# A change to a kernel

A Trainium2 kernel in raw Bass for eight cores. Each change is traced through the code before it is run; then its result is given, and at the end why.

## The inputs

From the reference program:

~~~python
kernel_name = 'mk_perceiver_d1_seqx_r2_bfb7d6'
~~~

The reference program's inputs, by name, type and shape, before any split over the cores:

~~~text
x: float32 [16, 64, 512]
ctx_768: float32 [16, 512, 384]
L0_xattn_Wq: float32 [512, 512]
L0_xattn_bq: float32 [512]
L0_xattn_Wk: float32 [384, 512]
L0_xattn_bk: float32 [512]
L0_xattn_Wv: float32 [384, 512]
L0_xattn_bv: float32 [512]
L0_xattn_Wo: float32 [512, 512]
L0_xattn_bo: float32 [512]
L0_attn_w_qkv: float32 [512, 3072]
L0_attn_w_out: float32 [1024, 512]
L0_attn_b_out: float32 [512]
L0_attn_ln_gamma: float32 [512]
L0_attn_ln_beta: float32 [512]
L0_ffn_W_fc: float32 [2048, 512]
L0_ffn_b_fc: float32 [2048]
L0_ffn_A_fc: float32 [16, 512]
L0_ffn_B_fc: float32 [2048, 16]
L0_ffn_W_proj: float32 [512, 2048]
L0_ffn_b_proj: float32 [512]
L0_ffn_A_proj: float32 [16, 2048]
L0_ffn_B_proj: float32 [512, 16]
~~~

## The kernel

This version passes the check below. Parts that the changes do not touch are left out, as marked.

~~~python
from contextlib import ExitStack
import numpy as np
import concourse.bass as bass
from concourse import mybir
from concourse.alu_op_type import AluOpType as ALU
ACT = mybir.ActivationFunctionType
F32 = mybir.dt.float32
F32R = mybir.dt.float32r
I32 = mybir.dt.int32
X, XY = mybir.AxisListType.X, mybir.AxisListType.XY
MAX = bass.bass_isa.ReduceOp.max
CORES = 8
P = 128
DMA = 16
BANK = 512
SBUF_FROM, SBUF_TO = 16512, 229144
B, Q, S, D, C = 2, 64, 512, 512, 384
TOK = B * Q
DC, CC, SC = D // P, C // P, S // P
HEADS, LHEADS, DH = 16, 32, 32
PAIRS = HEADS // 2
INNER = LHEADS * DH
G = INNER // P
F = 2048
FT = F // P
R = 16
LR = 32
SCALE = DH ** -0.5
CLAMP = 10000.0
REST = 1792
RESTS = 14
RING = 6
BY_VECTOR = (0, 6, 10)
VW = DH + 1
BY_SCALAR = 10
NANS = B * PAIRS + RESTS - len(BY_VECTOR)
QMAX = 127.0
MAGIC = 1.5 * 2.0 ** 23
LORA = 2.0
NORM_EPS = (1e-5, 1e-5, 1e-6, 1e-5)
PIECES = (4, 5, 0, 1, 2, 3)
class Arena:
    def __init__(self, nc, at, to):
        self.nc, self.at, self.to = nc, at, to
    def place(self, name, shape, dtype=F32):
        size = 4 * int(np.prod(shape[1:]))
        t = self.nc.alloc_sbuf_tensor_at(name, shape, dtype, offset=self.at)
        self.last = self.at
        self.at += -(-size // 32) * 32
        assert self.at <= self.to, (name, self.at, self.to)
        return t
    def over(self, name, shape, dtype):
        return self.nc.alloc_sbuf_tensor_at(name, shape, dtype, offset=self.last)
def perceiver(nc, a, out):
    with ExitStack() as st:
        def sem(name):
            return st.enter_context(nc.semaphore(name))
        pairs = [st.enter_context(nc.psum_tensor(f"banks{i}", [P, 2, BANK], F32)) for i in range(4)]
        keep = Arena(nc, SBUF_FROM, SBUF_TO)
        place = keep.place
        resid = place("resid", [P, D])
        ident = place("ident", [P, P])
        ones = place("ones", [P, P])
        xn = place("xn", [P, D])
        outs = keep.over("outs", [P, B, D // 2], F32)
        xnT = place("xnT", [P, DC, TOK])
        bo_rows = place("bo_rows", [P, D])
        col_biases = place("col_biases", [P, 3, DC])
        bq, bk, bv = (col_biases[:, i, :] for i in range(3))
# ... lines 70 to 76 left out
        bounds = [place(f"bounds{i}", [P, 1]) for i in range(2)]
        rawmax = [place(f"rawmax{i}", [P, 1]) for i in range(2)]
        negmax = [place(f"negmax{i}", [P, 1]) for i in range(2)]
        rsum = place("rsum", [P, 4])
        rowmax = [place(f"rowmax{i}", [P, 2, 4]) for i in range(2)]
        rowsum = [place(f"rowsum{i}", [P, 4, 2]) for i in range(2)]
        absmax = place("absmax", [P, 2, 4])
# ... lines 84 to 88 left out
        wq, wo, wqkv = place("wq", [P, DC, D]), place("wo", [P, DC, D]), place("wqkv", [P, 6, DC, BANK])
# ... lines 90 to 123 left out
        work_to = SBUF_TO
        cross = Arena(nc, work_at, work_to)
        keys[0] = cross.place("keys0", [P, PAIRS, S], F32R)
        vals = [cross.place(f"vals{b}", [P, SC, HEADS, VW]) for b in range(B)]
        qT = cross.place("qT", [P, DC, TOK])
        at = cross.over("at", [P, DC, B, Q], F32)
        q_high, q_low = (cross.place(n, [P, PAIRS, B, 2 * Q], F32R) for n in ("q_high", "q_low"))
        probs = [cross.place(f"probs{i}", [P, S]) for i in range(2)]
        probsT = [cross.place(f"probsT{i}", [P, S]) for i in range(2)]
        wv_raw = cross.place("wv_raw", [P, CC, D])
        latent = Arena(nc, work_at, work_to)
        wout = latent.place("wout", [P, G, D])
# ... lines 136 to 142 left out
        U, S_ps, T_ps, O_ps = ([pair[:, i, :] for i in range(2)] for pair in pairs)
# ... lines 144 to 153 left out
        ident_ready, ones_set, consts_set = sem("ident_ready"), sem("ones_set"), sem("consts_set")
# ... lines 155 to 157 left out
        q_ready, bq_scaled, q_biased, q_is_high, q_spread = sem("q_ready"), sem("bq_scaled"), sem("q_biased"), sem("q_is_high"), sem("q_spread")
        unit_ready, k_high, k_low, v_ready = sem("unit_ready"), sem("k_high"), sem("k_low"), sem("v_ready")
        scores_ready, rawmax_ready, max_ready, exp_done, clamped = (sem(n) for n in ("scores_ready", "rawmax_ready", "max_ready", "exp_done", "clamped"))
        turned, pv_ready, sum_inverted, out_taken = (sem(n) for n in ("turned", "pv_ready", "sum_inverted", "out_taken"))
        copied_by_dve, copied_by_act = sem("copied_by_dve"), sem("copied_by_act")
        nan_step, nan_summed = sem("nan_step"), sem("nan_summed")
        uniform_summed, uniform_copied, uniform_turned, uniform_ready, outs_turned, at_biased, at_ready = (sem(n) for n in ("uniform_summed", "uniform_copied", "uniform_turned", "uniform_ready", "outs_turned", "at_biased", "at_ready"))
        y_ready, x_biased, x_ready, beta_added = sem("y_ready"), sem("x_biased"), sem("x_ready"), sem("beta_added")
        piece_ready, piece_copied, lvals_zeroed, lvals_ready = sem("piece_ready"), sem("piece_copied"), sem("lvals_zeroed"), sem("lvals_ready")
        lscores_ready, lmax_ready, shifted, lexp_done = (sem(n) for n in ("lscores_ready", "lmax_ready", "shifted", "lexp_done"))
# ... lines 168 to 178 left out
        UNITS = [(kind, b, u) for b in range(B) for kind in ("keys", "values") for u in range(DC)]
        BESIDE = {0: [6], 1: [7], **{n: [n + 6] for n in range(2, 10)}}
        SEEN_BESIDE_BY_ACT = {1: (2,), 2: (3,), 3: (4,), 4: (5,), 6: (8,), 7: (9,), 8: (12,), 9: (13,)}
        SEEN_BESIDE_BY_DVE = {0: 0, 6: 6, 8: 10}
        WK_PARTS = slice(0, P), slice(P, 2 * P), slice(2 * P, D)
        def own(e):
            return slice(64 * e, 64 * e + 64)
        def unit_bank(w):
            return (U + S_ps)[w] if w < DC else U[w % 2]
        def used_up(w):
            kind, b, u = UNITS[w]
            return (k_low, 2 * (4 * b + u + 1)) if kind == "keys" else (v_ready, 4 * b + u + 1)
        def seen(i):
            pairs_before = sum(i >= v for v in BY_VECTOR)
            if any(i in (v, v + 1) for v in BY_VECTOR):
                return seen_by_dve, pairs_before
            return seen_by_act, i + 1 - 2 * pairs_before
        def turned_copied(n):
            return (copied_by_dve, n + 1) if n < BY_SCALAR else (copied_by_act, n + 1 - BY_SCALAR)
        def output_half(i):
            return slice((1 - i) * D // 2, (2 - i) * D // 2)
        def by_chunk(ap):
            return ap.rearrange("p (c n) -> p c n", c=4)
        def turned_norm(half):
            return norm_banks[half][:, 0:2 * P].rearrange("p (c n) -> p c n", c=2)
        def latent_values(k, b, e):
            to = lvals[b][64 * e:64 * e + 64, 8 * k:8 * k + 8, e, :]
            return to, S_ps[k][64 * b:64 * b + 64, :].rearrange("p (j e d) -> p j e d", j=8, e=2)[:, :, e, :]
        def octet(o):
            return lprobs[:, 4 * (o // 2):4 * (o // 2) + 4, 2 * (o % 2):2 * (o % 2) + 2, :]
        def queries(r):
            return qT[32 * r:32 * r + 32].rearrange("p c (b q) -> p c b q", b=B)
        def placed_queries(t, r, at_rows):
            by_half = t[32 * at_rows:32 * at_rows + 32].rearrange("p (c i) b n -> p c i b n", i=2)
            return by_half[:, :, r // 2, :, (r % 2) * Q:(r % 2 + 1) * Q]
        def high_queries(r, at_rows):
            return placed_queries(q_high, r, at_rows)
        def low_queries(r):
            return placed_queries(q_low, r, r)
        @block.sync
        def _(sp):
            sp.dma_start(wk_raw[:, :, WK_PARTS[0]], a["wk"][:, :, WK_PARTS[0]]).then_inc(wk_loaded[0], DMA)
            for c in range(CC):
                sp.dma_start(ctx_raw[0][:, c, :], a["ctx"][:, 0, c, :]).then_inc(ctx0_loaded[c], DMA)
            for i in (1, 2):
                sp.dma_start(wk_raw[:, :, WK_PARTS[i]], a["wk"][:, :, WK_PARTS[i]]).then_inc(wk_loaded[i], DMA)
            sp.dma_start(resid[:], a["x"]).then_inc(x_loaded, DMA)
            sp.dma_start(col_biases[:], a["col_biases"]).then_inc(cols_loaded, DMA)
            sp.dma_start(wv_raw[:], a["wv"]).then_inc(wv_loaded, DMA)
            sp.dma_start(wq[:], a["wq"]).then_inc(wq_loaded, DMA)
            sp.dma_start(ctx_raw[1][:], a["ctx"][:, 1]).then_inc(ctx1_loaded, DMA)
            for i in range(RESTS):
# ... lines 231 to 233 left out
                if i == 8:
                    sp.dma_start(wo[:], a["wo"]).then_inc(wo_loaded, DMA)
                    sp.dma_start(bo_rows[:], a["bo"].partition_broadcast(P)).then_inc(bo_loaded, DMA)
            for piece, last in zip(PIECES, (9, 9, 11, 12, 13, 13)):
# ... lines 238 to 241 left out
            sp.wait_ge(q_ready, 1)
            sp.dma_start(bout_row[:], a["b_out"].unsqueeze(0)).then_inc(rows_loaded, DMA)
            for n, t in (("gamma", gamma_rows), ("beta", beta_rows), ("b_proj", bproj_rows)):
                sp.dma_start(t[:], a[n].partition_broadcast(P)).then_inc(rows_loaded, DMA)
            sp.dma_start(aT_raw[:], a["aT"]).then_inc(lora_loaded, DMA)
            sp.wait_ge(unit_ready, len(UNITS))
            for i in range(4):
                sp.dma_start(wfc_raw[:, i, :], a["wfc"][:, i, :]).then_inc(wfc_loaded[i], DMA)
            sp.wait_ge(scores_ready, B * PAIRS)
            for i in range(4):
                sp.dma_start(wpj_raw[:, 4 * i:4 * i + 4, 0:D], a["wpj"][:, 4 * i:4 * i + 4, :]).then_inc(wpj_loaded[i], DMA)
# ... lines 253 to 262 left out
        def _(pool):
            pool.memset(ident[:], 0.0).then_inc(ident_ready, 1)
            pool.wait_ge(ident_ready, 1)
            pool.affine_select(out=ident[:], in_=ident[:], compare_op=ALU.not_equal, fill=1.0, base=0,
                               pattern=[[-1, P]], channel_multiplier=1).then_inc(ident_ready, 1)
            pool.memset(q_high[:].bitcast(F32), 0.0).then_inc(consts_set, 1)
            pool.memset(q_low[:].bitcast(F32), 0.0).then_inc(consts_set, 1)
            pool.memset(power[:], -0.5).then_inc(consts_set, 1)
            pool.memset(lowest[:], -CLAMP).then_inc(consts_set, 1)
            for b in range(B):
                pool.memset(vals[b][:, :, :, DH:VW], 1.0).then_inc(consts_set, 1)
            pool.wait_ge(consts_set, 6)
            def invert_deviation(k):
                pool.wait_ge(eps_added, k + 1)
                pool.tensor_tensor(rstd[:], variance[:], power[:], ALU.pow).then_inc(rstd_ready, 1)
            invert_deviation(0)
            pool.wait_ge(bo_loaded, DMA)
            pool.wait_ge(xn_ready, 2)
            pool.tensor_tensor(resid[:], resid[:], bo_rows[:], ALU.add).then_inc(x_biased, 1)
            invert_deviation(1)
            pool.wait_ge(pv_ready, B * PAIRS)
            for b in range(B):
                pool.memset(lvals[b][:], 0.0).then_inc(lvals_zeroed, 1)
            pool.wait_ge(xn_ready, 4)
            pool.wait_ge(rows_loaded, 4 * DMA)
            pool.tensor_tensor(resid[:], resid[:], beta_rows[:], ALU.add).then_inc(beta_added, 1)
            def whole_max(w):
                pool.wait_ge(wmax_ready, w + 1)
                pool.partition_all_reduce(allmax[:, w:w + 1], wmax[:, w:w + 1], P, MAX).then_inc(allmax_ready, 1)
            whole_max(0)
            whole_max(1)
            def low_rows(t, raw, k):
                rows, cols = slice(2 * LR, 3 * LR), slice(k * BANK, (k + 1) * BANK)
                pool.tensor_tensor(t[rows, cols], raw[rows, cols], t[rows, cols].bitcast(F32), ALU.subtract).then_inc(b_low, 1)
            pool.wait_ge(allmax_ready, 2)
            for k in range(F // BANK):
                pool.wait_ge(b_high, k // 2 + 1)
                low_rows(b_fc, bfc_raw, k)
            pool.wait_ge(b_low, F // BANK)
            invert_deviation(2)
            invert_deviation(3)
            pool.wait_ge(xn_ready, 6)
            pool.tensor_tensor(resid[:], resid[:], bproj_rows[:], ALU.add).then_inc(beta_added, 1)
            pool.wait_ge(beta_added, 2)
            pool.wait_ge(b_high, 3)
            low_rows(b_pj, bpj_raw, 0)
        @block.scalar
        def _(act):
            def see_rest(i):
                k = seen(i)[1]
                act.wait_ge(rest_loaded[(i + 2) % RING], (i // RING + 1) * DMA)
                act.activation(rest[(i + 2) % RING][:], rest[(i + 2) % RING][:], ACT.Copy, scale=0.0,
                               accum_out=nansum[:, B * PAIRS + k - 1:B * PAIRS + k]).then_inc(seen_by_act, 1)
            def unit(w):
                kind, b, u = UNITS[w]
                act.wait_ge(unit_ready, w + 1)
                if kind == "keys":
                    for e in range(2):
                        act.activation(keys[b][own(e), 2 * u + e, :], unit_bank(w)[own(e), :], ACT.Identity, bias=bk[own(e), u:u + 1]).then_inc(k_high, 1)
                else:
                    act.copy(vals[b][:, u, :, 0:DH], unit_bank(w)[:].rearrange("p (h d) -> p h d", h=HEADS)).then_inc(v_ready, 1)
            def take_norm(k):
                for half in range(2):
                    act.wait_ge(xn_turned, 2 * k + half + 1)
                    act.copy(xnT[:, 2 * half:2 * half + 2, :], turned_norm(half)).then_inc(xnT_ready, 1)
            def exponentials(n):
                act.wait_ge(max_ready, n + 1)
                if n >= 2:
                    act.wait_ge(turned, n - 1)
                act.activation(bounds[n % 2][:], lowest[:], ACT.Exp, bias=negmax[n % 2][:])
                act.activation(probs[n % 2][:], S_ps[n % 2][:], ACT.Exp, bias=negmax[n % 2][:],
                               accum_out=nansum[:, n:n + 1]).then_inc(exp_done, 1)
            def high_keys_weights(part):
                act.wait_ge(wk_loaded[part], DMA)
                act.copy(wkh[:, :, WK_PARTS[part]], wk_raw[:, :, WK_PARTS[part]]).then_inc(wk_high, 1)
            high_keys_weights(0)
            for c in range(CC):
# ... lines 340 to 348 left out
            act.wait_ge(wv_loaded, DMA)
            act.copy(wvh[:], wv_raw[:]).then_inc(wv_high, 1)
            act.wait_ge(q_ready, 1)
            act.wait_ge(bq_scaled, 1)
            for m in range(DC):
                act.activation(qT[:, m, :], T_ps[0][:, m * P:(m + 1) * P], ACT.Identity, bias=bqs[:, m:m + 1], scale=SCALE).then_inc(q_biased, 1)
            act.wait_ge(q_biased, DC)
            act.wait_ge(consts_set, 6)
            for r in range(4):
                act.copy(high_queries(r, r), queries(r)).then_inc(q_is_high, 1)
                if r == 1:
                    unit(3)
# ... lines 361 to 363 left out
                act.activation(cth[1][:, c, :], ctx_raw[1][:, c, :], ACT.Copy, accum_out=ctxsum[:, c, 1:2]).then_inc(ctx_high, 1)
            def copy_turned(n):
                act.wait_ge(turned, n + 1)
                act.wait_ge(pv_ready, n - 1)
                act.copy(probsT[n % 2][:], T_ps[n % 2][:]).then_inc(copied_by_act, 1)
            unit(5)
            for n in range(B * PAIRS):
                exponentials(n)
# ... lines 372 to 379 left out
            act.wait_ge(y_ready, 2)
            act.copy(ones_row[:], ones[0:1, :]).then_inc(bout_split, 1)
            act.copy(bout_high[:], bout_row[:]).then_inc(bout_split, 1)
            take_norm(1)
            def piece(k):
                act.wait_ge(piece_ready, k + 1)
                i = (0, 2, 1, 3)[k]
                act.copy(qkT[:, 4 * i:4 * i + 4, :], by_chunk((S_ps + T_ps)[k][:])).then_inc(piece_copied, 1)
            def values(k):
                act.wait_ge(piece_ready, 5 + k)
                act.wait_ge(lvals_zeroed, B)
                for e in range(2):
                    to, bank = latent_values(k, 0, e)
                    act.copy(to, bank).then_inc(lvals_ready, 1)
            def lexp(o):
                act.wait_ge(shifted, o + 1)
                heads = octet(o).rearrange("p g r k -> p g (r k)")
                act.activation(heads, heads, ACT.Exp, scale=SCALE).then_inc(lexp_done, 1)
            def copy_lturned(o):
                act.wait_ge(lturned, o + 1)
                act.copy(lprobsT[:, 4 * o:4 * o + 4, :], by_chunk(T_ps[o % 2][:])).then_inc(lturned_copied, 1)
            def take_louts(half):
                act.wait_ge(lpv_ready, 2 * half + 2)
                act.copy(louts[:, 4 * half:4 * half + 4, :], by_chunk(S_ps[half][:])).then_inc(louts_ready, 1)
            def fc_round(i):
                act.activation(wfc_raw[:, i, :], wfc_raw[:, i, :], ACT.Copy, scale=winv[:, 0:1], bias=MAGIC).then_inc(fc_rounded, 1)
            def pj_round(i):
                act.activation(wpj_raw[:, 4 * i:4 * i + 4, 0:D], wpj_raw[:, 4 * i:4 * i + 4, 0:D], ACT.Copy, scale=winv[:, 1:2], bias=MAGIC).then_inc(pj_rounded, 1)
# ... lines 408 to 443 left out
            def gelu(k):
                act.wait_ge(h_ready, k + 1)
                act.activation(h_rows[:, k * BANK:(k + 1) * BANK], (U + S_ps)[k][:], ACT.Gelu, scale=hscale[:]).then_inc(gelu_done, 1)
            def high(k):
                act.wait_ge(h_turned, k + 1)
                act.copy(h_high[:, 4 * k:4 * k + 4, :], by_chunk((T_ps + U)[k][:])).then_inc(h_is_high, 1)
# ... lines 450 to 456 left out
        def _(dve):
            def half_statistics(src, half):
                dve.bn_stats(stats[:, half, :], src).then_inc(half_seen, 1)
            def moments_of_halves(k):
                dve.wait_ge(half_seen, 2 * k + 2)
                dve.bn_aggr(moments[:], stats[:]).then_inc(moments_ready, 1)
                dve.wait_ge(moments_ready, k + 1)
                dve.tensor_scalar(variance[:], moments[:, 1:2], NORM_EPS[k], None, ALU.add).then_inc(eps_added, 1)
            def statistics(k):
                for half in range(2):
                    half_statistics(resid[:, half * D // 2:(half + 1) * D // 2], half)
                moments_of_halves(k)
                dve.wait_ge(rstd_ready, k + 1)
            def normalise():
                for half in range(2):
                    cols = slice(half * D // 2, (half + 1) * D // 2)
                    dve.tensor_scalar(xn[:, cols], resid[:, cols], moments[:, 0:1], rstd[:], ALU.subtract, ALU.mult).then_inc(xn_ready, 1)
            def low(dst, raw, high, done):
                dve.tensor_tensor(dst, raw, high.bitcast(F32), ALU.subtract).then_inc(done, 1)
            def unit(w):
                kind, b, u = UNITS[w]
                if kind == "keys":
                    dve.wait_ge(k_high, 2 * (4 * b + u + 1))
                    for e in range(2):
                        dve.scalar_tensor_tensor(keys[b][own(1 - e), 2 * u + e, :], unit_bank(w)[own(e), :], bk[own(e), u:u + 1],
                                                 keys[b][own(e), 2 * u + e, :].bitcast(F32), ALU.add, ALU.subtract).then_inc(k_low, 1)
            def see_rest(i):
                first, second = rest[(i + 2) % RING], rest[(i + 3) % RING]
                k = seen(i)[1]
                for n in (i, i + 1):
                    dve.wait_ge(rest_loaded[(n + 2) % RING], (n // RING + 1) * DMA)
                at_k = NANS - len(BY_VECTOR) + k - 1
                dve.scalar_tensor_tensor(first[:], first[:], 0.0, second[:], ALU.mult, ALU.mult, accum_out=nansum[:, at_k:at_k + 1]).then_inc(seen_by_dve, 1)
            dve.memset(ones[:], 1.0).then_inc(ones_set, 1)
            def low_keys_weights(part):
                dve.wait_ge(wk_high, part + 1)
                low(wkl[:, :, WK_PARTS[part]], wk_raw[:, :, WK_PARTS[part]], wkh[:, :, WK_PARTS[part]], wk_low)
            low_keys_weights(0)
# ... lines 495 to 502 left out
            dve.wait_ge(cols_loaded, DMA)
            dve.tensor_scalar(bqs[:], bq, SCALE, None, ALU.mult).then_inc(bq_scaled, 1)
            unit(0)
            unit(1)
# ... lines 507 to 522 left out
            def clamp(n):
                dve.wait_ge(exp_done, n + 1)
                dve.tensor_scalar(probs[n % 2][:], probs[n % 2][:], 1.0, bounds[n % 2][:], ALU.min, ALU.max).then_inc(clamped, 1)
            def copy_turned(n):
                dve.wait_ge(turned, n + 1)
                if n >= 2:
                    dve.wait_ge(pv_ready, n - 1)
                dve.tensor_copy(probsT[n % 2][:], T_ps[n % 2][:]).then_inc(copied_by_dve, 1)
            def take_outputs(g):
                b, half = g // 2, g % 2
                dve.wait_ge(pv_ready, 4 * g + 4)
                o = O_ps[g % 2][:, 0:8 * VW].rearrange("p (j e d) -> p j e d", j=4, e=2)
                dve.reciprocal(rsum[:], o[:, :, 0, DH]).then_inc(sum_inverted, 1)
                dve.wait_ge(sum_inverted, g + 1)
                for e in range(2):
                    rows = slice(64 * e, 64 * e + 64)
                    dst = outs[rows, b, half * P:(half + 1) * P].rearrange("p (h e) -> p h e", h=4)
                    dve.tensor_tensor(dst, o[rows, :, e, 0:DH], rsum[rows].unsqueeze(2).to_broadcast((64, 4, DH)), ALU.mult).then_inc(out_taken, 1)
            def bias_outputs(g):
                b, half = g // 2, g % 2
                chunks = slice(2 * half, 2 * half + 2)
                dve.wait_ge(outs_turned, g + 1)
                dve.tensor_tensor(at[:, chunks, b, :], U[b][:, half * P:(half + 1) * P].rearrange("p (k q) -> p k q", k=2),
                                  bv[:, chunks].unsqueeze(2).to_broadcast((P, 2, Q)), ALU.add).then_inc(at_biased, 1)
            def choose(chunks, batches):
                shape = (P, chunks.stop - chunks.start, batches.stop - batches.start, Q)
                dve.copy_predicated(at[:, chunks, batches], T_ps[0][:, 0:1].bitcast(I32).unsqueeze(1).unsqueeze(2).to_broadcast(shape),
                                    uniform[:, chunks, batches].unsqueeze(3).to_broadcast(shape)).then_inc(at_ready, 1)
            N = B * PAIRS
            maximum(0)
            for n in range(N):
# ... lines 554 to 560 left out
                if n == 0:
                    dve.wait_ge(ctx_high, 2 * CC)
                    low(ctl[1][:], ctx_raw[1][:], cth[1][:], ctx_low)
                    dve.tensor_scalar(ctxmean[:], ctxsum[:], 1.0 / S, None, ALU.mult).then_inc(mean_ready, 1)
                if n in SEEN_BESIDE_BY_DVE:
                    see_rest(SEEN_BESIDE_BY_DVE[n])
                if n % 4 == 2 and n > 4:
                    take_outputs(n // 4 - 1)
                if n == 12:
                    dve.wait_ge(uniform_summed, 1)
                    dve.tensor_copy(uniform_rows[:], U[0][0:B, :]).then_inc(uniform_copied, 1)
                if n == 14:
                    bias_outputs(0)
                    bias_outputs(1)
                    dve.wait_ge(uniform_turned, 1)
                    dve.tensor_tensor(uniform[:], U[0][:, DC * Q:DC * Q + DC * B].rearrange("p (k b) -> p k b", k=DC), bv.unsqueeze(2).to_broadcast((P, DC, B)), ALU.add).then_inc(uniform_ready, 1)
            dve.wait_ge(exp_done, N)
            dve.wait_ge(seen_by_act, RESTS - 2 * len(BY_VECTOR))
            dve.wait_ge(seen_by_dve, len(BY_VECTOR))
            dve.tensor_tensor(isnan[:], nansum[:], nansum[:], ALU.not_equal).then_inc(nan_step, 1)
            dve.wait_ge(nan_step, 1)
            dve.tensor_reduce(anynan[:], isnan[:], X, ALU.max).then_inc(nan_step, 1)
            bias_outputs(2)
            dve.wait_ge(nan_summed, 1)
            dve.wait_ge(uniform_ready, 1)
            dve.wait_ge(at_biased, 3)
            choose(slice(0, 2), slice(0, 2))
            choose(slice(2, 4), slice(0, 1))
            take_outputs(3)
            bias_outputs(3)
            dve.wait_ge(at_biased, 4)
            choose(slice(2, 4), slice(1, 2))
            dve.wait_ge(x_biased, 1)
            for half in range(2):
                cols = slice(half * D // 2, (half + 1) * D // 2)
                dve.wait_ge(y_ready, half + 1)
                dve.tensor_tensor(resid[:, cols], y_banks[half][:, 0:D // 2], resid[:, cols], ALU.add).then_inc(x_ready, 1)
                dve.wait_ge(x_ready, half + 1)
                half_statistics(resid[:, cols], half)
# ... lines 600 to 604 left out
            def lmaximum(o):
                dve.wait_ge(lscores_ready, o + 1)
                s = lscore_banks[o % 2].rearrange("p r (g k) -> p r g k", g=G)[:, :, 4 * (o // 2):4 * (o // 2) + 4, :]
                dve.tensor_reduce(rowmax[o % 2][:], s, X, ALU.max).then_inc(lmax_ready, 1)
                dve.wait_ge(lmax_ready, o + 1)
                dve.tensor_tensor(octet(o).rearrange("p g r k -> p r g k"), s, rowmax[o % 2][:].unsqueeze(3).to_broadcast((P, 2, 4, Q)), ALU.subtract).then_inc(shifted, 1)
            def lnormalise(o):
                dve.wait_ge(lexp_done, o + 1)
                dve.tensor_reduce(rowsum[o % 2][:], octet(o), X, ALU.add).then_inc(lsum_step, 1)
                dve.wait_ge(lsum_step, 2 * o + 1)
                dve.reciprocal(rowsum[o % 2][:], rowsum[o % 2][:]).then_inc(lsum_step, 1)
                dve.wait_ge(lsum_step, 2 * o + 2)
                dve.tensor_tensor(octet(o), octet(o), rowsum[o % 2][:].unsqueeze(3).to_broadcast((P, 4, 2, Q)), ALU.mult).then_inc(lnormed, 1)
            def values(k):
                dve.wait_ge(piece_ready, 5 + k)
                dve.wait_ge(lvals_zeroed, B)
                for e in range(2):
                    to, bank = latent_values(k, 1, e)
                    dve.tensor_copy(to, bank).then_inc(lvals_ready, 1)
            def part_max(w, i, raw, loaded, axes=X):
                dve.wait_ge(loaded, DMA)
                dve.tensor_reduce(absmax[:, w, i:i + 1], raw, axes, ALU.max, apply_absolute_value=True).then_inc(part_seen, 1)
            def fc_part(i):
                part_max(0, i, wfc_raw[:, i, :], wfc_loaded[i])
            def fc_whole(i):
                dve.wait_ge(fc_rounded, i + 1)
                dve.tensor_scalar(wfc[:, i, :], wfc_raw[:, i, :], MAGIC, None, ALU.subtract).then_inc(fc_ready, 1)
            def pj_whole(i):
                dve.wait_ge(pj_rounded, i + 1)
                dve.tensor_scalar(wpj[:, 4 * i:4 * i + 4, 0:D], wpj_raw[:, 4 * i:4 * i + 4, 0:D], MAGIC, None, ALU.subtract).then_inc(pj_ready, 1)
            def pj_part(i):
                part_max(1, i, wpj_raw[:, 4 * i:4 * i + 4, 0:D], wpj_loaded[i], XY)
            def whole_max(w):
                dve.wait_ge(part_seen, 4 * w + 4)
                dve.tensor_reduce(wmax[:, w:w + 1], absmax[:, w, :], X, ALU.max).then_inc(wmax_ready, 1)
# ... lines 640 to 728 left out
        def _(pe):
            def unit(w):
                kind, b, u = UNITS[w]
                if w >= DC:
                    pe.wait_ge(*used_up(w - (DC if w < DC + 2 else 2)))
                cols = slice(u * P, (u + 1) * P)
                if kind == "keys":
                    ops = [(l[:, c, cols], r[:, c, :]) for c in range(CC) for l, r in ((wkh, cth[b]), (wkl, cth[b]), (wkh, ctl[b]))]
                else:
                    ops = [(l[:, c, cols], r[:, c, :]) for c in range(CC) for l, r in ((cth[b], wvh), (cth[b], wvl), (ctl[b], wvh))]
                if w < 3:
                    pe.wait_ge(wk_low, w + 1)
                if w == DC:
                    pe.wait_ge(wv_low, 1)
                if w == 2 * DC:
                    pe.wait_ge(ctx_low, CC + 1)
                for k, (l, r) in enumerate(ops):
                    if w == 0 and k % 3 == 0:
                        pe.wait_ge(ctx_low, k // 3 + 1)
                    mm = pe.matmul(unit_bank(w)[:], l, r, start=(k == 0), stop=(k == len(ops) - 1))
                mm.then_inc(unit_ready, 1)
            def turn_norm(k):
                for half in range(2):
                    pe.wait_ge(xn_ready, 2 * k + half + 1)
                    for c in range(2):
                        at_c = (2 * half + c) * P
                        mm = pe.transpose(norm_banks[half][:, c * P:(c + 1) * P], xn[:, at_c:at_c + P], ident[:])
                    mm.then_inc(xn_turned, 1)
            def keep_warm(times, bank=S_ps[1]):
                for _ in range(times):
                    pe.matmul(bank[:, 0:P], ones[:], ones[:], start=True, stop=True)
# ... lines 760 to 784 left out
            def turn_probs(n):
                pe.wait_ge(clamped, n + 1)
                if n >= 2:
                    pe.wait_ge(*turned_copied(n - 2))
                for c in range(SC):
                    mm = pe.transpose(T_ps[n % 2][:, c * P:(c + 1) * P], probs[n % 2][:, c * P:(c + 1) * P], ident[:])
                mm.then_inc(turned, 1)
            def weighted_values(n):
                b, j, g = n // PAIRS, n % PAIRS, n // 4
                pe.wait_ge(*turned_copied(n))
                pe.wait_ge(v_ready, 4 * b + 4)
                if j % 4 == 0 and g >= 2:
                    pe.wait_ge(out_taken, 2 * (g - 1))
                for c in range(SC):
                    pair = vals[b][:, c].rearrange("p (g e j) d -> p g j e d", g=2, e=2)[:, j // 4, j % 4]
                    mm = pe.matmul(O_ps[g % 2][:, (j % 4) * 2 * VW:(j % 4 + 1) * 2 * VW], probsT[n % 2][:, c * P:(c + 1) * P], pair,
                                   start=(c == 0), stop=(c == SC - 1))
                mm.then_inc(pv_ready, 1)
            def turn_outputs(g):
                b, half = g // 2, g % 2
                pe.wait_ge(out_taken, 2 * (g + 1))
                pe.transpose(U[b][:, half * P:(half + 1) * P], outs[:, b, half * P:(half + 1) * P], ident[:]).then_inc(outs_turned, 1)
            def uniform_values(c):
                pe.wait_ge(mean_ready, 1)
                pe.wait_ge(*used_up(len(UNITS) - 2))
                mm = pe.matmul(U[0][0:B, :], ctxmean[:, c, :], wv_raw[:, c, :], start=(c == 0), stop=(c == CC - 1))
                if c == CC - 1:
                    mm.then_inc(uniform_summed, 1)
            def turn_uniform():
                pe.wait_ge(uniform_copied, 1)
                for k in range(DC):
                    mm = pe.transpose(U[0][:, DC * Q + k * B:DC * Q + (k + 1) * B], uniform_rows[:, k * P:(k + 1) * P], ident[0:B, 0:B])
                mm.then_inc(uniform_turned, 1)
            def project_attention(half, chunks):
                for k in chunks:
                    mm = pe.matmul(y_banks[half][:, 0:D // 2], at[:, k].rearrange("p b q -> p (b q)"), wo[:, k, half * D // 2:(half + 1) * D // 2], start=(k == 0), stop=(k == DC - 1))
                    if k == DC - 1:
                        mm.then_inc(y_ready, 1)
            N = B * PAIRS
            scores(0)
            unit(5)
            for n in range(N):
# ... lines 827 to 832 left out
                    keep_warm(2, U[1])
                if n >= 1:
                    turn_probs(n - 1)
                if n >= 2:
                    weighted_values(n - 2)
                if 10 <= n < 10 + CC:
                    uniform_values(n - 10)
                if n == 13:
                    turn_uniform()
                    turn_outputs(0)
                    turn_outputs(1)
            turn_probs(N - 1)
            weighted_values(N - 2)
            turn_outputs(2)
            pe.wait_ge(nan_step, 2)
            pe.matmul(T_ps[0][:, 0:1], ones[:], anynan[:], start=True, stop=True).then_inc(nan_summed, 1)
            weighted_values(N - 1)
            pe.wait_ge(wo_loaded, DMA)
            pe.wait_ge(at_ready, 2)
            project_attention(0, range(0, 2))
            turn_outputs(3)
            project_attention(1, range(0, 2))
            pe.wait_ge(at_ready, 3)
            project_attention(0, range(2, 4))
            project_attention(1, range(2, 4))
            keep_warm(12)
            turn_norm(1)
            keep_warm(2)
            def piece(k, beside=None):
                pe.wait_ge(wqkv_loaded[PIECES[k]], DMA)
                for m in range(4):
# ... lines 864 to 869 left out
                    if beside is not None:
                        lscores(beside, m)
            def values(k, beside=None):
                pe.wait_ge(wqkv_loaded[PIECES[4 + k]], DMA)
                pe.wait_ge(piece_copied, k + 1)
# ... lines 875 to 954 left out
            def add_lora(k):
                if k == 0:
                    pe.wait_ge(u_packed, 2)
                pe.wait_ge(b_low, k + 1)
                pe.matmul((U + S_ps)[k][:], u_fc[:], b_fc[:, k * BANK:(k + 1) * BANK], start=False, stop=True).then_inc(h_ready, 1)
            def turn_hidden(k):
                pe.wait_ge(gelu_done, k + 1)
                for i in range(4):
                    f = 4 * k + i
                    mm = pe.transpose((T_ps + U)[k][:, i * P:(i + 1) * P], h_rows[:, f * P:(f + 1) * P], ident[:])
                mm.then_inc(h_turned, 1)
# ... lines 966 to 974 left out
            def output_lora(half):
                bank = (S_ps[1], O_ps[1])[half]
                pe.matmul(bank[:, 0:D // 2], u_pj[:], b_pj[:, output_half(half)], start=(half == 0), stop=True).then_inc(z_ready, 1)
            hidden(0)
            pe.wait_ge(unscale_ready, 1)
            pe.transpose(T_ps[1][0:LR, 0:TOK], unscale[:], ident[:]).then_inc(unscale_turned, 1)
            pe.wait_ge(a_low, 2)
            parts = [(aT[:, c, 0:R], x[:, c, :]) for x in (xT_high, xT_low) for c in range(DC)] + [(aT[:, c, R:2 * R], xT_high[:, c, :]) for c in range(DC)]
# ... lines 983 to 1002 left out
            pe.wait_ge(u_step, 4)
            pe.transpose(S_ps[0][0:R, 0:TOK], u_rows[:], ident[:]).then_inc(u_ready, 1)
            project(2, 1)
            project(3, 1, range(2))
# ... lines 1007 to 1011 left out
SHAPES = {
# ... lines 1013 to 1016 left out
}
def chunks(w):
    return np.ascontiguousarray(w.reshape(-1, P, w.shape[1]).transpose(1, 0, 2))
def by_pair_group(v):
    return v.reshape(2, 4, 2, DH, *v.shape[1:]).swapaxes(1, 2).reshape(v.shape)
def pieces(w):
    blocks = w.reshape(DC, P, 6, BANK).transpose(1, 2, 0, 3)
    placed = np.empty_like(blocks)
    placed[:, list(PIECES)] = blocks[:, [0, 2, 1, 3, 4, 5]]
    return np.ascontiguousarray(placed)
def three_times(rows):
    padded = np.zeros((3, LR, rows.shape[1]), rows.dtype)
    padded[:, :len(rows)] = rows
    return padded.reshape(3 * LR, -1)
def columns(v):
    return v.reshape(DC, P).T
def kernel(x, ctx_768, L0_xattn_Wq, L0_xattn_bq, L0_xattn_Wk, L0_xattn_bk, L0_xattn_Wv, L0_xattn_bv, L0_xattn_Wo, L0_xattn_bo,
# ... lines 1034 to 1036 left out
    from concourse.bass_utils import run_bass_kernel_spmd
    x, ctx = np.asarray(x), np.asarray(ctx_768)
    every = {
        "wk": chunks(np.asarray(L0_xattn_Wk)), "wv": chunks(by_pair_group(np.asarray(L0_xattn_Wv).T).T), "wq": chunks(np.asarray(L0_xattn_Wq)),
        "wo": chunks(by_pair_group(np.asarray(L0_xattn_Wo))),
        "col_biases": np.ascontiguousarray(np.stack([columns(np.asarray(L0_xattn_bq)), columns(np.asarray(L0_xattn_bk)),
                                                     columns(by_pair_group(np.asarray(L0_xattn_bv)))], axis=1)),
        "bo": np.asarray(L0_xattn_bo), "b_out": np.asarray(L0_attn_b_out), "gamma": np.asarray(L0_attn_ln_gamma),
        "beta": np.asarray(L0_attn_ln_beta), "b_proj": np.asarray(L0_ffn_b_proj),
        "wqkv": pieces(np.asarray(L0_attn_w_qkv)),
# ... lines 1047 to 1052 left out
    for core in range(CORES):
# ... lines 1054 to 1062 left out
    args = {name: nc.dram_tensor(f"{name}_dram", shape, F32, kind="ExternalInput").ap() for name, shape in SHAPES.items()}
    out = nc.dram_tensor("out_dram", (P, D), F32, kind="ExternalOutput").ap()
# ... lines 1065 to 1068 left out
~~~

## The check

Each version is built for the chip and then run in the instruction-level simulator with its race detector on. The run must end, and the outputs must be finite and agree with the reference within bounds. A version can fail by a data race, a semaphore race, a deadlock, NaN or inf, wrong values, a read of memory that it has not written, or a refusal by the build. The simulator fills memory that was never written with NaN and refuses most reads of bytes that still belong to an earlier tile.

## Change 1, to the kernel above

~~~diff
--- before.py
+++ after.py
@@ -31,7 +31,6 @@
 RESTS = 14
 RING = 6
 BY_VECTOR = (0, 6, 10)
-VW = DH + 1
 BY_SCALAR = 10
 NANS = B * PAIRS + RESTS - len(BY_VECTOR)
 QMAX = 127.0
@@ -62,7 +61,7 @@
         ident = place("ident", [P, P])
         ones = place("ones", [P, P])
         xn = place("xn", [P, D])
-        outs = keep.over("outs", [P, B, D // 2], F32)
+        probsT_2 = keep.over("probsT2", [P, S], F32)
         xnT = place("xnT", [P, DC, TOK])
         bo_rows = place("bo_rows", [P, D])
         col_biases = place("col_biases", [P, 3, DC])
@@ -77,7 +76,7 @@
         bounds = [place(f"bounds{i}", [P, 1]) for i in range(2)]
         rawmax = [place(f"rawmax{i}", [P, 1]) for i in range(2)]
         negmax = [place(f"negmax{i}", [P, 1]) for i in range(2)]
-        rsum = place("rsum", [P, 4])
+        rsum = [place(f"rsum{i}", [P, Q]) for i in range(2)]
         rowmax = [place(f"rowmax{i}", [P, 2, 4]) for i in range(2)]
         rowsum = [place(f"rowsum{i}", [P, 4, 2]) for i in range(2)]
         absmax = place("absmax", [P, 2, 4])
@@ -124,12 +123,12 @@
         work_to = SBUF_TO
         cross = Arena(nc, work_at, work_to)
         keys[0] = cross.place("keys0", [P, PAIRS, S], F32R)
-        vals = [cross.place(f"vals{b}", [P, SC, HEADS, VW]) for b in range(B)]
+        vals = [cross.place(f"vals{b}", [P, SC, HEADS, DH]) for b in range(B)]
         qT = cross.place("qT", [P, DC, TOK])
         at = cross.over("at", [P, DC, B, Q], F32)
         q_high, q_low = (cross.place(n, [P, PAIRS, B, 2 * Q], F32R) for n in ("q_high", "q_low"))
         probs = [cross.place(f"probs{i}", [P, S]) for i in range(2)]
-        probsT = [cross.place(f"probsT{i}", [P, S]) for i in range(2)]
+        probsT = [cross.place(f"probsT{i}", [P, S]) for i in range(2)] + [probsT_2]
         wv_raw = cross.place("wv_raw", [P, CC, D])
         latent = Arena(nc, work_at, work_to)
         wout = latent.place("wout", [P, G, D])
@@ -158,10 +157,10 @@
         q_ready, bq_scaled, q_biased, q_is_high, q_spread = sem("q_ready"), sem("bq_scaled"), sem("q_biased"), sem("q_is_high"), sem("q_spread")
         unit_ready, k_high, k_low, v_ready = sem("unit_ready"), sem("k_high"), sem("k_low"), sem("v_ready")
         scores_ready, rawmax_ready, max_ready, exp_done, clamped = (sem(n) for n in ("scores_ready", "rawmax_ready", "max_ready", "exp_done", "clamped"))
-        turned, pv_ready, sum_inverted, out_taken = (sem(n) for n in ("turned", "pv_ready", "sum_inverted", "out_taken"))
+        turned, pv_ready, sum_inverted, out_scaled = (sem(n) for n in ("turned", "pv_ready", "sum_inverted", "out_scaled"))
         copied_by_dve, copied_by_act = sem("copied_by_dve"), sem("copied_by_act")
         nan_step, nan_summed = sem("nan_step"), sem("nan_summed")
-        uniform_summed, uniform_copied, uniform_turned, uniform_ready, outs_turned, at_biased, at_ready = (sem(n) for n in ("uniform_summed", "uniform_copied", "uniform_turned", "uniform_ready", "outs_turned", "at_biased", "at_ready"))
+        uniform_summed, uniform_copied, uniform_turned, uniform_ready, at_biased, at_ready = (sem(n) for n in ("uniform_summed", "uniform_copied", "uniform_turned", "uniform_ready", "at_biased", "at_ready"))
         y_ready, x_biased, x_ready, beta_added = sem("y_ready"), sem("x_biased"), sem("x_ready"), sem("beta_added")
         piece_ready, piece_copied, lvals_zeroed, lvals_ready = sem("piece_ready"), sem("piece_copied"), sem("lvals_zeroed"), sem("lvals_ready")
         lscores_ready, lmax_ready, shifted, lexp_done = (sem(n) for n in ("lscores_ready", "lmax_ready", "shifted", "lexp_done"))
@@ -195,6 +194,9 @@
             return seen_by_act, i + 1 - 2 * pairs_before
         def turned_copied(n):
             return (copied_by_dve, n + 1) if n < BY_SCALAR else (copied_by_act, n + 1 - BY_SCALAR)
+        CHUNKS = B * DC
+        def probs_taken(n):
+            return pv_ready, (n - 3) // 2 + 1
         def output_half(i):
             return slice((1 - i) * D // 2, (2 - i) * D // 2)
         def by_chunk(ap):
@@ -269,9 +271,7 @@
             pool.memset(q_low[:].bitcast(F32), 0.0).then_inc(consts_set, 1)
             pool.memset(power[:], -0.5).then_inc(consts_set, 1)
             pool.memset(lowest[:], -CLAMP).then_inc(consts_set, 1)
-            for b in range(B):
-                pool.memset(vals[b][:, :, :, DH:VW], 1.0).then_inc(consts_set, 1)
-            pool.wait_ge(consts_set, 6)
+            pool.wait_ge(consts_set, 4)
             def invert_deviation(k):
                 pool.wait_ge(eps_added, k + 1)
                 pool.tensor_tensor(rstd[:], variance[:], power[:], ALU.pow).then_inc(rstd_ready, 1)
@@ -280,7 +280,7 @@
             pool.wait_ge(xn_ready, 2)
             pool.tensor_tensor(resid[:], resid[:], bo_rows[:], ALU.add).then_inc(x_biased, 1)
             invert_deviation(1)
-            pool.wait_ge(pv_ready, B * PAIRS)
+            pool.wait_ge(pv_ready, CHUNKS)
             for b in range(B):
                 pool.memset(lvals[b][:], 0.0).then_inc(lvals_zeroed, 1)
             pool.wait_ge(xn_ready, 4)
@@ -320,7 +320,7 @@
                     for e in range(2):
                         act.activation(keys[b][own(e), 2 * u + e, :], unit_bank(w)[own(e), :], ACT.Identity, bias=bk[own(e), u:u + 1]).then_inc(k_high, 1)
                 else:
-                    act.copy(vals[b][:, u, :, 0:DH], unit_bank(w)[:].rearrange("p (h d) -> p h d", h=HEADS)).then_inc(v_ready, 1)
+                    act.copy(vals[b][:, u], unit_bank(w)[:].rearrange("p (h d) -> p h d", h=HEADS)).then_inc(v_ready, 1)
             def take_norm(k):
                 for half in range(2):
                     act.wait_ge(xn_turned, 2 * k + half + 1)
@@ -353,7 +353,7 @@
             for m in range(DC):
                 act.activation(qT[:, m, :], T_ps[0][:, m * P:(m + 1) * P], ACT.Identity, bias=bqs[:, m:m + 1], scale=SCALE).then_inc(q_biased, 1)
             act.wait_ge(q_biased, DC)
-            act.wait_ge(consts_set, 6)
+            act.wait_ge(consts_set, 4)
             for r in range(4):
                 act.copy(high_queries(r, r), queries(r)).then_inc(q_is_high, 1)
                 if r == 1:
@@ -364,8 +364,8 @@
                 act.activation(cth[1][:, c, :], ctx_raw[1][:, c, :], ACT.Copy, accum_out=ctxsum[:, c, 1:2]).then_inc(ctx_high, 1)
             def copy_turned(n):
                 act.wait_ge(turned, n + 1)
-                act.wait_ge(pv_ready, n - 1)
-                act.copy(probsT[n % 2][:], T_ps[n % 2][:]).then_inc(copied_by_act, 1)
+                act.wait_ge(*probs_taken(n))
+                act.copy(probsT[n % 3][:], T_ps[n % 2][:]).then_inc(copied_by_act, 1)
             unit(5)
             for n in range(B * PAIRS):
                 exponentials(n)
@@ -525,25 +525,17 @@
                 dve.tensor_scalar(probs[n % 2][:], probs[n % 2][:], 1.0, bounds[n % 2][:], ALU.min, ALU.max).then_inc(clamped, 1)
             def copy_turned(n):
                 dve.wait_ge(turned, n + 1)
-                if n >= 2:
-                    dve.wait_ge(pv_ready, n - 1)
-                dve.tensor_copy(probsT[n % 2][:], T_ps[n % 2][:]).then_inc(copied_by_dve, 1)
-            def take_outputs(g):
-                b, half = g // 2, g % 2
-                dve.wait_ge(pv_ready, 4 * g + 4)
-                o = O_ps[g % 2][:, 0:8 * VW].rearrange("p (j e d) -> p j e d", j=4, e=2)
-                dve.reciprocal(rsum[:], o[:, :, 0, DH]).then_inc(sum_inverted, 1)
-                dve.wait_ge(sum_inverted, g + 1)
-                for e in range(2):
-                    rows = slice(64 * e, 64 * e + 64)
-                    dst = outs[rows, b, half * P:(half + 1) * P].rearrange("p (h e) -> p h e", h=4)
-                    dve.tensor_tensor(dst, o[rows, :, e, 0:DH], rsum[rows].unsqueeze(2).to_broadcast((64, 4, DH)), ALU.mult).then_inc(out_taken, 1)
-            def bias_outputs(g):
-                b, half = g // 2, g % 2
-                chunks = slice(2 * half, 2 * half + 2)
-                dve.wait_ge(outs_turned, g + 1)
-                dve.tensor_tensor(at[:, chunks, b, :], U[b][:, half * P:(half + 1) * P].rearrange("p (k q) -> p k q", k=2),
-                                  bv[:, chunks].unsqueeze(2).to_broadcast((P, 2, Q)), ALU.add).then_inc(at_biased, 1)
+                if n >= 3:
+                    dve.wait_ge(*probs_taken(n))
+                dve.tensor_copy(probsT[n % 3][:], T_ps[n % 2][:]).then_inc(copied_by_dve, 1)
+            def take_outputs(t):
+                b, k = t // DC, t % DC
+                dve.wait_ge(pv_ready, t + 1)
+                dve.reciprocal(rsum[t % 2][:], O_ps[t % 2][:, Q:2 * Q]).then_inc(sum_inverted, 1)
+                dve.wait_ge(sum_inverted, t + 1)
+                dve.tensor_tensor(at[:, k, b, :], O_ps[t % 2][:, 0:Q], rsum[t % 2][:], ALU.mult).then_inc(out_scaled, 1)
+                dve.wait_ge(out_scaled, t + 1)
+                dve.tensor_scalar(at[:, k, b, :], at[:, k, b, :], bv[:, k:k + 1], None, ALU.add).then_inc(at_biased, 1)
             def choose(chunks, batches):
                 shape = (P, chunks.stop - chunks.start, batches.stop - batches.start, Q)
                 dve.copy_predicated(at[:, chunks, batches], T_ps[0][:, 0:1].bitcast(I32).unsqueeze(1).unsqueeze(2).to_broadcast(shape),
@@ -564,14 +556,12 @@
                     dve.tensor_scalar(ctxmean[:], ctxsum[:], 1.0 / S, None, ALU.mult).then_inc(mean_ready, 1)
                 if n in SEEN_BESIDE_BY_DVE:
                     see_rest(SEEN_BESIDE_BY_DVE[n])
-                if n % 4 == 2 and n > 4:
-                    take_outputs(n // 4 - 1)
+                if n % 2 == 0 and n > 3:
+                    take_outputs(n // 2 - 2)
                 if n == 12:
                     dve.wait_ge(uniform_summed, 1)
                     dve.tensor_copy(uniform_rows[:], U[0][0:B, :]).then_inc(uniform_copied, 1)
                 if n == 14:
-                    bias_outputs(0)
-                    bias_outputs(1)
                     dve.wait_ge(uniform_turned, 1)
                     dve.tensor_tensor(uniform[:], U[0][:, DC * Q:DC * Q + DC * B].rearrange("p (k b) -> p k b", k=DC), bv.unsqueeze(2).to_broadcast((P, DC, B)), ALU.add).then_inc(uniform_ready, 1)
             dve.wait_ge(exp_done, N)
@@ -580,16 +570,15 @@
             dve.tensor_tensor(isnan[:], nansum[:], nansum[:], ALU.not_equal).then_inc(nan_step, 1)
             dve.wait_ge(nan_step, 1)
             dve.tensor_reduce(anynan[:], isnan[:], X, ALU.max).then_inc(nan_step, 1)
-            bias_outputs(2)
+            take_outputs(CHUNKS - 2)
             dve.wait_ge(nan_summed, 1)
             dve.wait_ge(uniform_ready, 1)
-            dve.wait_ge(at_biased, 3)
-            choose(slice(0, 2), slice(0, 2))
-            choose(slice(2, 4), slice(0, 1))
-            take_outputs(3)
-            bias_outputs(3)
-            dve.wait_ge(at_biased, 4)
-            choose(slice(2, 4), slice(1, 2))
+            dve.wait_ge(at_biased, CHUNKS - 1)
+            choose(slice(0, 3), slice(0, 2))
+            choose(slice(3, 4), slice(0, 1))
+            take_outputs(CHUNKS - 1)
+            dve.wait_ge(at_biased, CHUNKS)
+            choose(slice(3, 4), slice(1, 2))
             dve.wait_ge(x_biased, 1)
             for half in range(2):
                 cols = slice(half * D // 2, (half + 1) * D // 2)
@@ -789,21 +778,20 @@
                 for c in range(SC):
                     mm = pe.transpose(T_ps[n % 2][:, c * P:(c + 1) * P], probs[n % 2][:, c * P:(c + 1) * P], ident[:])
                 mm.then_inc(turned, 1)
-            def weighted_values(n):
-                b, j, g = n // PAIRS, n % PAIRS, n // 4
-                pe.wait_ge(*turned_copied(n))
+            def weighted_values(t):
+                b, k = t // DC, t % DC
+                pe.wait_ge(*turned_copied(2 * t))
+                pe.wait_ge(*turned_copied(2 * t + 1))
                 pe.wait_ge(v_ready, 4 * b + 4)
-                if j % 4 == 0 and g >= 2:
-                    pe.wait_ge(out_taken, 2 * (g - 1))
-                for c in range(SC):
-                    pair = vals[b][:, c].rearrange("p (g e j) d -> p g j e d", g=2, e=2)[:, j // 4, j % 4]
-                    mm = pe.matmul(O_ps[g % 2][:, (j % 4) * 2 * VW:(j % 4 + 1) * 2 * VW], probsT[n % 2][:, c * P:(c + 1) * P], pair,
-                                   start=(c == 0), stop=(c == SC - 1))
+                if t >= 2:
+                    pe.wait_ge(out_scaled, t - 1)
+                for part in range(2):
+                    for c in range(SC):
+                        for i in range(4):
+                            probs_of = probsT[(2 * t + i // 2) % 3][:, c * P + i % 2 * Q:c * P + (i % 2 + 1) * Q]
+                            weights = ones[:, 0:DH] if part else vals[b][:, c, 4 * k + i, :]
+                            mm = pe.matmul(O_ps[t % 2][DH * i:DH * (i + 1), part * Q:(part + 1) * Q], weights, probs_of, start=(c == 0), stop=(c == SC - 1))
                 mm.then_inc(pv_ready, 1)
-            def turn_outputs(g):
-                b, half = g // 2, g % 2
-                pe.wait_ge(out_taken, 2 * (g + 1))
-                pe.transpose(U[b][:, half * P:(half + 1) * P], outs[:, b, half * P:(half + 1) * P], ident[:]).then_inc(outs_turned, 1)
             def uniform_values(c):
                 pe.wait_ge(mean_ready, 1)
                 pe.wait_ge(*used_up(len(UNITS) - 2))
@@ -833,28 +821,24 @@
                     keep_warm(2, U[1])
                 if n >= 1:
                     turn_probs(n - 1)
-                if n >= 2:
-                    weighted_values(n - 2)
+                if n % 2 == 1 and n >= 3:
+                    weighted_values(n // 2 - 1)
                 if 10 <= n < 10 + CC:
                     uniform_values(n - 10)
                 if n == 13:
                     turn_uniform()
-                    turn_outputs(0)
-                    turn_outputs(1)
             turn_probs(N - 1)
-            weighted_values(N - 2)
-            turn_outputs(2)
             pe.wait_ge(nan_step, 2)
+            pe.wait_ge(*turned_copied(N - 2))
             pe.matmul(T_ps[0][:, 0:1], ones[:], anynan[:], start=True, stop=True).then_inc(nan_summed, 1)
-            weighted_values(N - 1)
+            weighted_values(CHUNKS - 1)
             pe.wait_ge(wo_loaded, DMA)
             pe.wait_ge(at_ready, 2)
-            project_attention(0, range(0, 2))
-            turn_outputs(3)
-            project_attention(1, range(0, 2))
+            project_attention(0, range(0, 3))
+            project_attention(1, range(0, 3))
             pe.wait_ge(at_ready, 3)
-            project_attention(0, range(2, 4))
-            project_attention(1, range(2, 4))
+            project_attention(0, range(3, 4))
+            project_attention(1, range(3, 4))
             keep_warm(12)
             turn_norm(1)
             keep_warm(2)
@@ -1017,8 +1001,6 @@
 }
 def chunks(w):
     return np.ascontiguousarray(w.reshape(-1, P, w.shape[1]).transpose(1, 0, 2))
-def by_pair_group(v):
-    return v.reshape(2, 4, 2, DH, *v.shape[1:]).swapaxes(1, 2).reshape(v.shape)
 def pieces(w):
     blocks = w.reshape(DC, P, 6, BANK).transpose(1, 2, 0, 3)
     placed = np.empty_like(blocks)
@@ -1037,10 +1019,10 @@
     from concourse.bass_utils import run_bass_kernel_spmd
     x, ctx = np.asarray(x), np.asarray(ctx_768)
     every = {
-        "wk": chunks(np.asarray(L0_xattn_Wk)), "wv": chunks(by_pair_group(np.asarray(L0_xattn_Wv).T).T), "wq": chunks(np.asarray(L0_xattn_Wq)),
-        "wo": chunks(by_pair_group(np.asarray(L0_xattn_Wo))),
+        "wk": chunks(np.asarray(L0_xattn_Wk)), "wv": chunks(np.asarray(L0_xattn_Wv)), "wq": chunks(np.asarray(L0_xattn_Wq)),
+        "wo": chunks(np.asarray(L0_xattn_Wo)),
         "col_biases": np.ascontiguousarray(np.stack([columns(np.asarray(L0_xattn_bq)), columns(np.asarray(L0_xattn_bk)),
-                                                     columns(by_pair_group(np.asarray(L0_xattn_bv)))], axis=1)),
+                                                     columns(np.asarray(L0_xattn_bv))], axis=1)),
         "bo": np.asarray(L0_xattn_bo), "b_out": np.asarray(L0_attn_b_out), "gamma": np.asarray(L0_attn_ln_gamma),
         "beta": np.asarray(L0_attn_ln_beta), "b_proj": np.asarray(L0_ffn_b_proj),
         "wqkv": pieces(np.asarray(L0_attn_w_qkv)),
~~~

### Trace

1. Inventory, in diff order.
 - `VW` goes; `outs` over `xn` becomes `probsT_2` [P, 512] over `xn`.
 - `rsum` becomes two [P, 64] tiles. `vals` loses its ones column. `probsT` has three slots.
 - `out_taken` becomes `out_scaled`; `outs_turned` goes. `CHUNKS` = 8 and `probs_taken` are new.
 - Pool: two memsets go, the `consts_set` count is 4, and the `pv_ready` wait is `CHUNKS`.
 - ACT: `vals[b][:, u]` copy, `consts_set` 4, `copy_turned` modulo 3.
 - DVE: `copy_turned`, a new `take_outputs(t)`, no `bias_outputs`, a new loop schedule and new `choose` slices.
 - PE: `weighted_values(t)` writes transposed outputs into `O_ps`; `turn_outputs` goes; one wait is added before the NaN matmul; `project_attention` splits 3+1.
 - Host: `by_pair_group` goes.

2. Space. `rsum` grows from 32 to 512 bytes, +480 in `keep`. Each `vals` shrinks from 4·16·33·4 = 8448 to 8192, −512 in `cross`. If `work_at` follows `keep`, `cross` ends 32 bytes lower. The `latent` total is not printed. `probsT_2` is 2048 bytes, exactly the size of `xn`, and `keep.last` still points at `xn` when `over` is called.

3. Does `probsT_2` clash with `xn`? The first write is DVE `copy_turned(2)` after `turned` ≥ 3. PE issued the `turn_norm` reads of `xn` earlier, and the Trainium skill's TensorE page states that matmuls start and complete in program order. The next `xn` write is the second `normalise`, after DVE has waited for `pv_ready` ≥ 8 in `take_outputs(7)`, past the last read of slot 2 (n=14). The overlay holds on both sides.

4. Slot reuse. Copy n writes slot n%3, last used by n−3, which tile (n−3)//2 reads; `probs_taken` asks for (n−3)//2+1.
 - n=3: `pv_ready` ≥ 1.
 - n=10 (first on ACT): 7//2+1 = 4, so tile 3 (copies 6, 7) is done.
 - n=15: 7, so tile 6 (12, 13) is done.
 Each value is exactly the tile that reads the old slot.

5. Can the loop deadlock? PE runs `weighted_values(n // 2 - 1)` at odd n: tile 0 at n=3, tile 1 at n=5, tile 6 at n=15, tile 7 after the loop.
 - Tile 1 needs copies 2 and 3. Copy 3 needs `pv_ready` 1 from n=3, and `turned` 4 from `turn_probs(3)` at n=4.
 - Copy 5 needs `pv_ready` 2 from n=5, as the old copy 5 needed the old product 3, also issued at n=5.
 - ACT copy 11 needs `pv_ready` 5 from n=11; tile 5 at n=13 uses it.
 - DVE takes tile 0 at n=4, tile 5 at n=14; each was issued by PE one trip earlier, the old spacing (old n=6 waited on PE n=5).
 - Tile t waits for `out_scaled` ≥ t−1: tile 2 at PE n=7 needs `take_outputs(0)` at DVE n=4.
 The printed chain has no cycle. `maximum`, `scores` and the hidden loop lines are unseen.

6. Heads and layout. `placed_queries` puts row group r of chunk c into pair 2c + r//2, half r%2, so a pair holds heads 2j and 2j+1. Tile t uses head 4k+i with probabilities 2t + i//2, half i%2: for t=5, b=1, k=1, i=3 gives head 7 and copy 11, pair 3, half 1, which is head 7. Output row 32i+d of chunk k is natural feature order, so natural `wv`, `wo` and `bv` agree. `ctxmean` times natural `wv_raw` gives `uniform` in the same order.

7. New matmuls. Stationary is [128, 32], moving is [128, 64], all F32; the output starts at partition 32i, one of 0/32/64/96, which the skill's TensorE page allows as column tiles. Four accumulations are open in one bank at once. Does a `start` wipe a neighbour? The skill's PSUM page gives the zero region of `first_mm` as the bank times the quadrants written, and each i owns one quadrant, so no. Part 1 starts at columns 64 to 127 only after part 0 has summed all four c; only bits are cleared, so part 0's data stays. Part 1 uses `ones`, giving each row the same key sum.

8. `take_outputs`. The reciprocal reads columns 64:128 and writes `rsum[t % 2]`; the `sum_inverted` wait precedes the multiply; `out_scaled` precedes the in-place bias add. The multiply has one PSUM and one SBUF tensor input, as required. `rsum[t % 2]` reuse at t+2 follows the wait `out_scaled` ≥ t+1 on the same queue. Bank reuse is covered by `out_scaled`, and the reciprocal's read was waited for before that increment.

9. `at` lies over `qT` and is now first written near n=4, not n=14. Could `qT` still be read? Tile 0 needs copies 0 and 1, hence the scores of pairs 0 and 1. Pair 0 takes r=0,1 and pair 1 takes r=2,3, and each `queries(r)` copy covers all chunks. So both pairs together depend on every r. Which spread and low-part semaphores `scores` waits on is not printed; the data dependence itself reaches all four groups.

10. Removed constants. Four `consts_set` increments remain (`q_high`, `q_low`, `power`, `lowest`) and both printed waits ask for 4. No printed line reads a ones column any more.

11. Tail. The NaN matmul overwrites `T_ps[0]`, whose reader is copy 14 on ACT. The removed product of 14 had carried that wait; `turned_copied(N - 2)` replaces it. DVE then takes tile 6 and waits for `at_biased` 7, so chunks 0–2 of both batches and chunk 3 of batch 0 exist for the first two `choose` calls. Tile 7 follows, then count 8 and the third `choose`. PE projects chunks 0–2 at `at_ready` 2 and chunk 3 at 3; `take_outputs(7)` writes only chunk 3.

12. Removed waits. `turn_outputs(3)` made PE wait for the last `O_ps[1]` read before `project_attention(1, …)`. Now only `at_ready` 2 stands there. That matters only if `y_banks[1]` is `O_ps[1]`, and `y_banks` is not printed. The `U[0]` reads are covered by `uniform_ready` before `at_ready`.

13. Pool's `lvals` memset waits for `pv_ready` 8, the true end of all products, as 16 was before. Its place against the shifted `cross` tiles is hidden.

14. Weighing. No printed line yields a fault. The riskiest new access is the early `at` write over `qT`, closed by `dve.wait_ge(pv_ready, t + 1)` through the dependence on pairs 0 and 1. The remaining doubt is hidden placement: `y_banks` and the latent overlays, where a race would be the likely failure. The forecast is a pass.

Verdict before the run: it passes the check (chance of passing: 75 in 100).

### Result

The version passed the check.

## Why change 1 passed

A near version failed with a data race:

~~~text
PsumBankConflict: PSUM bank conflict (core 0): PE WRITE(banks2) and the earlier Activation READ(banks2) both use PSUM bank 4, partitions 0-31, and nothing orders them: the earlier instruction is Activation instruction #89 and engine PE is only synchronized with Activation instructions through #88.
Prior Instruction I-456 : ACT TensorCopy wait:S[pv_ready]>=6 out=[dt.float32@probsT2_53_set:[[512, 128], [1, 512]]] in=[dt.float32@banks2_set:[[1024, 128], [1, 512]]]  update:S[copied_by_act]++1
[cut]
~~~

From that version to this one:

~~~diff
--- before.py
+++ after.py
@@ -830,4 +830,5 @@
             turn_probs(N - 1)
             pe.wait_ge(nan_step, 2)
+            pe.wait_ge(*turned_copied(N - 2))
             pe.matmul(T_ps[0][:, 0:1], ones[:], anynan[:], start=True, stop=True).then_inc(nan_summed, 1)
             weighted_values(CHUNKS - 1)
~~~

The place that the near version broke is the NaN matmul. It writes `T_ps[0][:, 0:1]`, the bank whose transposes ACT's `copy_turned(14)` reads. In the original kernel `weighted_values(N - 2)` stood ahead of it on PE and began with `pe.wait_ge(*turned_copied(n))`, so PE had waited for copy 14. The change moves the product of copy 14, and its wait with it, into tile 7, `weighted_values(CHUNKS - 1)`, after the matmul. The added `pe.wait_ge(*turned_copied(N - 2))` restores the order: `copied_by_act` ≥ 5.

The near version lacks exactly that line. Its message names the read: an ACT copy waiting for `pv_ready` ≥ 6, which is `(14 - 3) // 2 + 1`, and writing `probsT2`, slot 14 % 3 = 2, from `banks2`. The part of the message shown does not name the PE instruction, but the code leaves only the NaN matmul: it is the one PE write to `T_ps[0]` between `turn_probs(14)`, which copy 14 waits for, and `weighted_values(CHUNKS - 1)`, which waits for copy 14. PE was ordered with ACT only through #88, and the copy is #89: `nan_step` brings `exp_done` ≥ 16 and `seen_by_act`, not copy 14.

The rule comes from the message and the Trainium skill's PSUM page: two engines on one bank and quadrant must be ordered. The matmul also overwrites a column copy 14 reads.

The trace in hindsight. The forecast was right. Step 11 decided it: it names copy 14 as the reader of `T_ps[0]` and `turned_copied(N - 2)` as the replacement for the wait that left with the old product. Step 14 ranks the early `at` write as riskiest, while the near run shows the `T_ps[0]` overwrite failing once its wait is missing. Steps 5, 9, 12 and 13 rest partly on left-out lines: the loop bodies and `scores`, the low-part semaphores, `y_banks`, and the latent placement. The pass settles those doubts for the simulator, with no race or deadlock found; nothing was run on a chip.

To carry over. When a change moves or merges PE work that carried a semaphore wait, list the later PE writes to the same PSUM bank that leaned on that wait, and check that each still has a wait covering the last reader.
